# A change to a kernel

A Trainium2 kernel in raw Bass. Each change is traced through the code before it is run; then its result is given, and at the end why.

## The inputs

From the reference program:

~~~python
kernel_name = 'mk_vit_tower_d1_tok_img768_r4_f95233'
~~~

The reference program's inputs, by name, type and shape:

~~~text
x: float32 [64, 3, 96, 96]
L0_tok_proj_w: float32 [192, 768]
L0_tok_proj_b: float32 [192]
L0_tok_cls_token: float32 [1, 1, 192]
L0_tok_pos_embedding: float32 [1, 37, 192]
L0_attn_W_lin: float32 [576, 192]
L0_attn_b_lin: float32 [576]
L0_attn_conv_w: float32 [576, 1, 3]
L0_attn_conv_b: float32 [576]
L0_attn_W_out: float32 [192, 192]
L0_attn_b_out: float32 [192]
L0_attn_h_param: float32 [2, 192, 512]
L0_attn_win_b: float32 [1, 192, 1]
L0_attn_alphas: float32 [1, 192, 1]
L0_attn_Bmat: float32 [2, 1, 192, 1]
L0_ffn_weights_in: float32 [21, 192]
L0_ffn_weights_out: float32 [21, 192]
~~~

## The kernel

This version passes the check below. Parts that the changes do not touch are left out, as marked.

~~~python
from contextlib import ExitStack
import numpy as np
import concourse.bass as bass
from concourse import mybir
F32 = mybir.dt.float32
ALU = mybir.AluOpType
ACT = mybir.ActivationFunctionType
AX_X = mybir.AxisListType.X
IMAGES = 64
CHANNELS_IN, SIDE, PATCH = 3, 96, 16
PATCHES = (SIDE // PATCH) ** 2
SEQ = PATCHES + 1
POS = 40
TILE_IMAGES = 3
ROWS = TILE_IMAGES * POS
TILES = -(-IMAGES // TILE_IMAGES)
SLOTS = TILES * TILE_IMAGES
D = 192
KDIM = CHANNELS_IN * PATCH * PATCH
KCH = KDIM // 128
GROUPS = 3
DG = D // GROUPS
ORDERS = 2
ZC = (ORDERS + 1) * D
ZCH = [(c, min(128, ZC - c)) for c in range(0, ZC, 128)]
EPS = 1e-5
MAXLEN = 512
NODES = 21
TREE = 31
BATCH = 4
# ... lines 31 to 38 stand in the diff
            return ctx.enter_context(nc.sbuf_tensor(name, shape, F32))
        def sem(name):
            return ctx.enter_context(nc.semaphore(name))
        bank = [ctx.enter_context(nc.psum_tensor(f"bank{i}", [128, 512], F32)) for i in range(8)]
        ident_sb = sb("ident_sb", [128, 128])
        groupsum_sb = sb("groupsum_sb", [ROWS, ROWS])
        wproj_sb = sb("wproj_sb", [128, KCH, D])
        posb_sb = sb("posb_sb", [ROWS, 2, D])
        pos_sb = sb("pos_sb", [ROWS, D])
# ... lines 48 to 54 stand in the diff
        tconst_sb = sb("tconst_sb", [ROWS, 3, POS])
        neghalf = sb("neghalf", [ROWS, BATCH])
        xbuf = sb("xbuf", [128, BATCH, KCH * ROWS])
        h = sb("h", [ROWS, TILES, D])
        u = sb("u", [ROWS, 2 * BATCH, D])
        stats = sb("stats", [ROWS, 2, 6])
        mv = sb("mv", [ROWS, TILES, 2])
        vareps = sb("vareps", [ROWS, BATCH])
# ... lines 63 to 69 stand in the diff
        stage = sb("stage", [ROWS, BATCH, GROUPS, ORDERS + 1, DG])
        X3 = sb("X3", [ROWS, SLOTS, ORDERS + 1, DG])
        toep = [sb(f"toep{i}", [ROWS, DG, ROWS]) for i in range(ORDERS)]
        filt1 = sb("filt1", [ROWS, DG, POS])
        prep = toep[1][:, :, :].rearrange("p a b -> p (a b)").rearrange("p (n a b) -> p n a b", n=3, b=POS)
        hfilt, env = prep[:, 0:2], prep[:, 2]
# ... lines 76 to 84 stand in the diff
        def part(n):
            used[0] += n
            return tflat[:, used[0] - n:used[0]]
        act_ = [part(len(ts) * NODES).rearrange("p (t n) -> p t n", n=NODES) for ts in HALVES]
        sgn = [part(len(ts) * 15).rearrange("p (t n) -> p t n", n=15) for ts in HALVES]
        reach = [part(len(ts) * (TREE + 1)).rearrange("p (t n) -> p t n", n=TREE + 1) for ts in HALVES]
        coef = [part(len(ts) * (TREE + 1)).rearrange("p (t n) -> p t n", n=TREE + 1) for ts in HALVES]
        q = [part(len(ts) * 8).rearrange("p (t n) -> p t n", n=8) for ts in HALVES]
        last = [part(len(ts) * 6).rearrange("p (t n) -> p t n", n=6) for ts in HALVES]
        sums = [part(len(ts) * 2).rearrange("p (t n) -> p t n", n=2) for ts in HALVES]
# ... lines 95 to 100 stand in the diff
        ones_ready = sem("ones_ready")
        pos_ready = sem("pos_ready")
        tok_ready = sem("tok_ready")
        h_ready = sem("h_ready")
        st_ready = sem("st_ready")
        mv_ready = sem("mv_ready")
        ve_ready = sem("ve_ready")
        rstd_ready = sem("rstd_ready")
        u_ready = sem("u_ready")
        uT_ready = sem("uT_ready")
        uT_copied = sem("uT_copied")
        z_ready = sem("z_ready")
        tap2_ready = sem("tap2_ready")
        tap1_ready = sem("tap1_ready")
        zc_ready = sem("zc_ready")
        xs_ready = sem("xs_ready")
        v_ready = sem("v_ready")
        max_ready = sem("max_ready")
        exp_ready = sem("exp_ready")
        rsum_ready = sem("rsum_ready")
        gate_ready = sem("gate_ready")
        vtok_ready = sem("vtok_ready")
        moved = [sem(f"moved{k}") for k in range(2)]
        env_raw = sem("env_raw")
        env_exp = sem("env_exp")
        filt_step = sem("filt_step")
        norm_sum = sem("norm_sum")
        norm_all = sem("norm_all")
        norm_fix = sem("norm_fix")
        rnorm_ready = sem("rnorm_ready")
        toep_zero = sem("toep_zero")
        toep_in = [sem(f"toep_in{i}") for i in range(ORDERS)]
# ... lines 133 to 135 left out
        wout_ready = sem("wout_ready")
        vT_ready = sem("vT_ready")
        vT_copied = sem("vT_copied")
        o_ready = sem("o_ready")
# ... lines 140 to 143 left out
        rstd2_ready = sem("rstd2_ready")
        n2_ready = sem("n2_ready")
        n2T_ready = sem("n2T_ready")
        n2T_copied = sem("n2T_copied")
# ... lines 148 to 153 left out
        ffn_ready = sem("ffn_ready")
        out_ready = sem("out_ready")
        stored = sem("stored")
# ... lines 157 to 163 stand in the diff
            sp.dma_start(wproj_sb[:, :, :], wproj).then_inc(w_first, 16)
            def load(t):
                if t >= BATCH:
                    sp.wait_ge(tok_ready, t - BATCH + 1)
# ... lines 168 to 188 stand in the diff
                t0, s0 = 2 * p, (2 * p) % BATCH
                for j in range(TILE_IMAGES):
                    for g in range(GROUPS):
                        sp.dma_start(
                            X3[g * POS:(g + 1) * POS, TILE_IMAGES * t0 + j:TILE_IMAGES * (t0 + 1) + j + 1:TILE_IMAGES]
                            .rearrange("p b a d -> p b (a d)"),
                            stage[j * POS:(j + 1) * POS, s0:s0 + 2, g].rearrange("p t a d -> p t (a d)"),
                        ).then_inc(moved[p % 2], 16)
            def place(i):
                sp.wait_ge(filt_step, 9)
                sp.wait_ge(toep_zero, i + 1)
                src = hfilt[:, 0] if i == 0 else filt1[:, :, :]
# ... lines 201 to 214 stand in the diff
                sp.dma_start(out[:, 2 * p:2 * p + 2, :], h[:, 2 * p:2 * p + 2, :]).then_inc(stored, 16)
            sp.wait_ge(stored, 16 * len(PAIRS))
# ... lines 217 to 223 stand in the diff
                return nc.gpsimd.tensor_tensor(o, a, b, ALU.add)
            full = [ROWS, DG, POS]
            def over_pos(ap):
# ... lines 227 to 230 left out
            mult(env, over_pos(hpar_sb[:, 0]), over_ch(tconst_sb[:, 0])).then_inc(env_raw, 1)
            nc.gpsimd.memset(toep[0][:, :, :], 0.0).then_inc(toep_zero, 1)
            def rsqrt(g, var, mv_sem, ve_sem, out_sem):
                ts = STEPS[g]
                pool.wait_ge(mv_sem, ts[-1] + 1)
                nc.gpsimd.tensor_scalar(vareps[:, 0:len(ts)], mv[:, ts[0]:ts[-1] + 1, 1], EPS, None, ALU.add).then_inc(ve_sem, 1)
                pool.wait_ge(ve_sem, g + 1)
                nc.gpsimd.tensor_tensor(rstd[:, ts[0]:ts[-1] + 1], vareps[:, 0:len(ts)], neghalf[:, 0:len(ts)],
                                        ALU.pow).then_inc(out_sem, 1)
            pool.wait_ge(const_ready, 2)
# ... lines 241 to 243 left out
            add(env, env, over_pos(hpar_sb[:, 1])).then_inc(filt_step, 1)
            pool.wait_ge(filt_step, 1)
            mult(hfilt[:, 0], hfilt[:, 0], env).then_inc(filt_step, 1)
            mult(hfilt[:, 1], hfilt[:, 1], env).then_inc(filt_step, 1)
            def softmax_scale(t):
                pool.wait_ge(exp_ready, 2 * t + 2)
                pool.wait_ge(rsum_ready, t + 1)
                for i in range(ORDERS):
                    s = stage[:, t % BATCH, :, i, :]
                    ins = nc.gpsimd.tensor_scalar(s, s, rsum[:, t, i:i + 1], None, ALU.mult)
                ins.then_inc(gate_ready, 1)
            for g in range(len(STEPS)):
# ... lines 256 to 259 left out
                if g == 1:
                    pool.wait_ge(rnorm_ready, 1)
                    mult(hfilt[:, 0], hfilt[:, 0], over_ch(rnorm[:, 0])).then_inc(filt_step, 1)
                    mult(hfilt[:, 1], hfilt[:, 1], over_ch(rnorm[:, 1])).then_inc(filt_step, 1)
                if g == 2:
                    mult(env, over_pos(hpar_sb[:, 2]), over_ch(tconst_sb[:, 2])).then_inc(filt_step, 1)
                    pool.wait_ge(filt_step, 6)
                    add(hfilt[:, 0], hfilt[:, 0], env).then_inc(filt_step, 1)
                    pool.wait_ge(filt_step, 7)
                    mult(env, over_pos(hpar_sb[:, 3]), over_ch(tconst_sb[:, 2])).then_inc(filt_step, 1)
                    pool.wait_ge(filt_step, 8)
                    add(filt1[:, :, :], hfilt[:, 1], env).then_inc(filt_step, 1)
            pool.wait_ge(toep_in[0], 16 * GROUPS)
            pool.wait_ge(filt_step, 9)
# ... lines 274 to 277 left out
        def _(act):
            def evac_T(src, pair, ready, copied, dstA, dstB):
                act.wait_ge(ready, pair + 1)
                c = (2 * pair % BATCH) * ROWS
                nc.scalar.copy(dstA[:, c:c + 2 * ROWS], src[0:128, 0:2 * ROWS]).then_inc(copied, 1)
# ... lines 283 to 323 stand in the diff
            def gelu(k):
                act.wait_ge(logit_ready, k + 1)
                n = len(HALVES[k])
                nc.scalar.activation(act_[k], bank[3 if k == 0 else 6][0:ROWS, 0:n * NODES].rearrange("p (t n) -> p t n", n=NODES),
                                     ACT.Gelu).then_inc(gelu_ready, 1)
            def c_evac(g):
                act.wait_ge(cT_ready, g + 1)
                if g:
                    act.wait_ge(ffn_ready, 2 * g)
                n = len(STEPS[g]) * ROWS
                nc.scalar.copy(coefT[:, 0:n], bank[7][0:NODES, 0:n]).then_inc(cT_copied, 1)
            for g in range(len(STEPS)):
                for t in STEPS[g]:
# ... lines 337 to 351 stand in the diff
                return nc.vector.tensor_tensor(o, a, b, op)
            nc.vector.memset(uTB[64:65, :], 1.0).then_inc(ones_ready, 1)
            dve.wait_ge(w_first, 32)
            tt(pos_sb[:, :], posb_sb[:, 0], posb_sb[:, 1], ALU.add).then_inc(pos_ready, 1)
            dve.wait_ge(pos_ready, 1)
            def moments(t, h_sem, st_sem, mv_sem):
                dve.wait_ge(h_sem, t + 1)
# ... lines 359 to 425 stand in the diff
                    dve.wait_ge(y_ready, n + 1)
                    gate = X3[:, 0:IMAGES, i, k * BLK:(k + 1) * BLK].rearrange("p b d -> p d b")
                    v = X3[:, 0:IMAGES, ORDERS, k * BLK:(k + 1) * BLK].rearrange("p b d -> p d b")
                    y = bank[[0, 1, 4, 5][n % 4]][0:ROWS, :].rearrange("p (d b) -> p d b", d=BLK)
                    tt(ytmp[n % 2], y, gate, ALU.mult).then_inc(gated, 1)
                    dve.wait_ge(gated, n + 1)
                    tt(v, v, ytmp[n % 2], ALU.add).then_inc(v_added, 1)
                    n += 1
            def residual(ts):
                for t in ts:
                    dve.wait_ge(o_ready, t + 1)
                    tt(h[:, t], bank[4 + t % 2][0:ROWS, 0:D], h[:, t], ALU.add).then_inc(h2_ready, 1)
                    moments(t, h2_ready, st2_ready, mv2_ready)
            steps = [0]
            def link(ins):
                ins.then_inc(tree, 1)
                steps[0] += 1
                dve.wait_ge(tree, steps[0])
            def walk(k):
                ts = HALVES[k]
                a, s, r, c, qq = act_[k], sgn[k], reach[k], coef[k], q[k]
                dve.wait_ge(gelu_ready, k + 1)
                logits = bank[3 if k == 0 else 6][0:ROWS, 0:len(ts) * NODES].rearrange("p (t n) -> p t n", n=NODES)
                link(nc.vector.tensor_scalar(s, logits[:, :, 0:15], 0.0, None, ALU.is_gt))
                nc.vector.tensor_copy(r[:, :, 2:3], s[:, :, 0:1])
                nc.vector.tensor_scalar(r[:, :, 1:2], s[:, :, 0:1], -1.0, 1.0, ALU.mult, ALU.add)
                link(tt(c[:, :, 2:3], a[:, :, 0:1], s[:, :, 0:1], ALU.mult))
                link(tt(c[:, :, 1:2], a[:, :, 0:1], c[:, :, 2:3], ALU.subtract))
                for lo, hi in ((1, 3), (3, 7), (7, 15)):
                    w = hi - lo
                    right = slice(2 * lo + 2, 2 * hi + 1, 2)
                    left = slice(2 * lo + 1, 2 * hi, 2)
                    tt(r[:, :, right], r[:, :, lo:hi], s[:, :, lo:hi], ALU.mult)
                    link(tt(qq[:, :, 0:w], r[:, :, lo:hi], a[:, :, lo:hi], ALU.mult))
                    tt(r[:, :, left], r[:, :, lo:hi], r[:, :, right], ALU.subtract)
                    link(tt(c[:, :, right], qq[:, :, 0:w], s[:, :, lo:hi], ALU.mult))
                    link(tt(c[:, :, left], qq[:, :, 0:w], c[:, :, right], ALU.subtract))
                nl = NODES - 1
                nc.vector.tensor_reduce(sums[k][:, :, 0:1], c[:, :, nl:TREE], AX_X, ALU.add)
                link(nc.vector.tensor_reduce(sums[k][:, :, 1:2], r[:, :, nl:TREE], AX_X, ALU.add))
                link(nc.vector.tensor_copy(r[:, :, nl:nl + 1], sums[k][:, :, 1:2]))
                link(tt(last[k], r[:, :, 15:NODES], a[:, :, 15:NODES], ALU.mult))
                link(nc.vector.tensor_reduce(sums[k][:, :, 1:2], last[k], AX_X, ALU.add))
                link(tt(sums[k][:, :, 0:1], sums[k][:, :, 0:1], sums[k][:, :, 1:2], ALU.add))
# ... lines 470 to 557 stand in the diff
                n_pairs = len([p for p in range(len(PAIRS)) if p % 2 == k])
                pe.wait_ge(moved[k], 16 * MOVES * n_pairs)
            n = 0
            for i in range(ORDERS):
                pe.wait_ge(toep_in[i], 16 * GROUPS)
                for k in range(NBLK):
# ... lines 564 to 567 left out
                    for j in range(BLK):
                        d = k * BLK + j
                        ins = mm(bank[[0, 1, 4, 5][n % 4]][0:ROWS, j * IMAGES:(j + 1) * IMAGES], toep[i][:, d, :],
                                 X3[:, 0:IMAGES, ORDERS, d], start=True, stop=True)
# ... lines 572 to 610 stand in the diff
                for n_, t in enumerate(ts):
                    ins = nc.tensor.transpose(bank[7][0:NODES, n_ * ROWS:(n_ + 1) * ROWS],
                                              coef[half][:, t - HALVES[half][0], 0:NODES], ident_sb[0:ROWS, 0:ROWS])
                ins.then_inc(cT_ready, 1)
# ... lines 615 to 624 stand in the diff
                    ins.then_inc(ffn_ready, 1)
            for g, ts in enumerate(STEPS):
                for t in ts:
                    v_turn(t)
                    if t:
                        project(t - 1)
                if g == len(STEPS) - 1:
# ... lines 632 to 641 stand in the diff
    a = {k: np.asarray(v) for k, v in i.items()}
    side = SIDE // PATCH
    f = np.float32
# ... lines 645 to 647 left out
    xT = x.reshape(TILES, ROWS, KCH, 128).transpose(0, 3, 2, 1).reshape(TILES, 128, KCH * ROWS)
    wproj = a["L0_tok_proj_w"].T.reshape(KCH, 128, D).transpose(1, 0, 2)
    posb = np.zeros((TILE_IMAGES, POS, 2, D), f)
# ... lines 651 to 653 left out
    wl = a["L0_attn_W_lin"].T
    wlinB = np.zeros((65, ZC), f)
    wlinB[:64], wlinB[64] = wl[128:], a["L0_attn_b_lin"]
# ... lines 657 to 665 stand in the diff
    unused = np.ones((GROUPS, POS, POS), f)
    diag = np.zeros((GROUPS, POS, POS), f)
    t = (np.arange(MAXLEN, dtype=f) / f(MAXLEN - 1)).astype(f)
# ... lines 669 to 673 left out
    tconst = np.stack([tau, unused, diag], 2).reshape(ROWS, 3, POS)
    hpar = np.zeros((GROUPS, POS, 4, DG), f)
# ... lines 676 to 678 left out
        hpar[:, :, 2 + o] = a["L0_attn_Bmat"][o].reshape(GROUPS, 1, DG)
    groupsum = np.tile(np.eye(POS, dtype=f), (GROUPS, GROUPS))
    wi = np.zeros((256, NODES), f)
# ... lines 682 to 688 stand in the diff
    from concourse.bass_utils import run_bass_kernel_spmd
    nc = bacc.Bacc("TRN2", target_bir_lowering=False, num_devices=1)
    arrays, args = {}, []
# ... lines 692 to 698 left out
    rows = r.results[0]["out_rows"].reshape(TILE_IMAGES, POS, TILES, D).transpose(2, 0, 1, 3)
    return rows.reshape(SLOTS, POS, D)[:IMAGES, :SEQ]
~~~

## The check

Each version is built for the chip and then run in the instruction-level simulator with its race detector on. The run must end, and the outputs must be finite and agree with the reference within bounds. A version can fail by a data race, a semaphore race, a deadlock, NaN or inf, wrong values, a read of memory that it has not written, or a refusal by the build. The simulator fills memory that was never written with NaN and refuses most reads of bytes that still belong to an earlier tile.

## Change 1, to the kernel above

~~~diff
--- before.py
+++ after.py
@@ -31,8 +31,9 @@
 STEPS = [list(range(t, min(t + BATCH, TILES))) for t in range(0, TILES, BATCH)]
 BLK = 8
 NBLK = DG // BLK
-HALVES = [STEPS[0] + STEPS[1] + STEPS[2], STEPS[3] + STEPS[4] + STEPS[5]]
-def build(nc, xT, wproj, posb, wlinA, wlinB, convw, wout, hraw, hpar, tconst, ident, groupsum, wffi, wffo, out):
+LATE = 4
+HALVES = [sum(STEPS[:LATE], []), sum(STEPS[LATE:], [])]
+def build(nc, xT, wproj, posb, wlinA, wlinB, convw, woutA, woutB, hraw, hpar, tconst, ident, groupsum, wffi, wffo, out):
     ctx = ExitStack()
     with ctx:
         def sb(name, shape):
@@ -48,7 +49,8 @@
         wlinA_sb = sb("wlinA_sb", [128, ZC])
         wlinB_sb = sb("wlinB_sb", [65, ZC])
         convw_sb = sb("convw_sb", [128, len(ZCH), 4])
-        wout_sb = sb("wout_sb", [65, GROUPS, D])
+        woutA_sb = sb("woutA_sb", [128, D])
+        woutB_sb = sb("woutB_sb", [65, D])
         wffi_sb = sb("wffi_sb", [128, 2, NODES])
         wffo_sb = sb("wffo_sb", [NODES, D])
         hpar_sb = sb("hpar_sb", [ROWS, 4, DG])
@@ -63,7 +65,7 @@
         rstd = sb("rstd", [ROWS, TILES])
         uTA = sb("uTA", [128, BATCH * ROWS])
         uTB = sb("uTB", [65, BATCH * ROWS])
-        zc = sb("zc", [128, len(ZCH), BATCH * ROWS])
+        zc = sb("zc", [128, 2, len(ZCH), BATCH * ROWS])
         nmax = sb("nmax", [ROWS, TILES, ORDERS])
         esum = sb("esum", [ROWS, TILES, ORDERS])
         rsum = sb("rsum", [ROWS, TILES, ORDERS])
@@ -76,9 +78,10 @@
         norm = sb("norm", [ROWS, ORDERS, POS])
         rnorm = sb("rnorm", [ROWS, ORDERS, POS])
         xflat = xbuf[:, :, :].rearrange("p a b -> p (a b)")
-        zflat = zc[:, :, :].rearrange("p a b -> p (a b)")
+        zflat = zc[:, 0].rearrange("p a b -> p (a b)")
         ytmp = [zflat[0:ROWS, k * 512:(k + 1) * 512].rearrange("p (a b) -> p a b", a=BLK) for k in range(2)]
-        VT = [xflat[0:65, k * 360:(k + 1) * 360] for k in range(2)]
+        vTA = [xflat[:, k * ROWS:(k + 1) * ROWS] for k in range(2)]
+        vTB = [xflat[0:65, (2 + k) * ROWS:(3 + k) * ROWS] for k in range(2)]
         n2TA, n2TB = uTA, uTB
         tflat = toep[0][:, :, :].rearrange("p a b -> p (a b)")
         used = [0]
@@ -95,6 +98,7 @@
         coefT = toep[1][:, :, :].rearrange("p a b -> p (a b)")[0:NODES, 0:BATCH * ROWS]
         w_first = sem("w_first")
         w_rest = sem("w_rest")
+        w_late = sem("w_late")
         w_filt = sem("w_filt")
         x_in = [sem(f"x_in{k}") for k in range(BATCH)]
         const_ready = sem("const_ready")
@@ -157,7 +161,13 @@
         PAIRS = [[ts[k], ts[k + 1]] for ts in STEPS for k in range(0, len(ts), 2)]
         MOVES = GROUPS * TILE_IMAGES
         def f_bank(p):
-            return bank[3] if p < 6 else bank[p % 2]
+            return bank[(3, 0, 1, 4)[p % 4]]
+        def v_bank(t):
+            return bank[1 if t % 2 else 7]
+        def xs_bank(t):
+            return bank[3 if t % 2 else 6]
+        def tok_bank(t):
+            return bank[t % 2 if t < 2 * BATCH else 0]
         block = ctx.enter_context(nc.Block())
         @block.sync
         def _(sp):
@@ -168,21 +178,19 @@
                 sp.dma_start(xbuf[:, t % BATCH, :], xT[t]).then_inc(x_in[t % BATCH], 16)
             load(0)
             sp.dma_start(posb_sb[:, :, :], posb).then_inc(w_first, 16)
-            sp.dma_start(ident_sb[:, :], ident).then_inc(w_rest, 16)
             for t in STEPS[0][1:]:
                 load(t)
+            for dst, src in ((ident_sb[:, :], ident), (wlinA_sb[:, :], wlinA), (wlinB_sb[:, :], wlinB),
+                             (convw_sb[:, :, :], convw)):
+                sp.dma_start(dst, src).then_inc(w_rest, 16)
             sp.dma_start(hpar_sb[:, :, :], hpar).then_inc(w_filt, 16)
             sp.dma_start(tconst_sb[:, :, :], tconst).then_inc(w_filt, 16)
-            for dst, src in ((wlinA_sb[:, :], wlinA), (wlinB_sb[:, :], wlinB), (convw_sb[:, :, :], convw)):
-                sp.dma_start(dst, src).then_inc(w_rest, 16)
-            for t in STEPS[1][:1]:
+            for t in STEPS[1]:
                 load(t)
             sp.dma_start(hfilt, hraw).then_inc(w_filt, 16)
-            for dst, src in ((groupsum_sb[:, :], groupsum), (wout_sb[:, :, :], wout),
+            for dst, src in ((groupsum_sb[:, :], groupsum), (woutA_sb[:, :], woutA), (woutB_sb[:, :], woutB),
                              (wffi_sb[:, :, :], wffi), (wffo_sb[:, :], wffo)):
-                sp.dma_start(dst, src).then_inc(w_rest, 16)
-            for t in STEPS[1][1:]:
-                load(t)
+                sp.dma_start(dst, src).then_inc(w_late, 16)
             def move(p):
                 sp.wait_ge(gate_ready, 2 * p + 2)
                 sp.wait_ge(vtok_ready, 2 * p + 2)
@@ -201,14 +209,15 @@
                 for g in range(GROUPS):
                     a, b = g * POS, (g + 1) * POS
                     sp.dma_start(toep[i][a:b, :, a:b], src[a:b]).then_inc(toep_in[i], 16)
-            for g in range(len(STEPS)):
+            for g in range(len(STEPS) + 1):
                 if g + 2 < len(STEPS):
                     for t in STEPS[g + 2]:
                         load(t)
-                if g == 4:
+                if g == 5:
                     place(0)
-                for k in range(0, len(STEPS[g]), 2):
-                    move(STEPS[g][k] // 2)
+                if g:
+                    for k in range(0, len(STEPS[g - 1]), 2):
+                        move(STEPS[g - 1][k] // 2)
             place(1)
             for p in range(len(PAIRS)):
                 sp.wait_ge(out_ready, p + 1)
@@ -217,7 +226,7 @@
         @block.gpsimd
         def _(pool):
             nc.gpsimd.memset(neghalf[:, :], -0.5).then_inc(const_ready, 1)
-            nc.gpsimd.memset(zc[:, :, :], 0.0).then_inc(const_ready, 1)
+            nc.gpsimd.memset(zc[:, :, :, :], 0.0).then_inc(const_ready, 1)
             def mult(o, a, b):
                 return nc.gpsimd.tensor_tensor(o, a, b, ALU.mult)
             def add(o, a, b):
@@ -283,41 +292,47 @@
                 nc.scalar.copy(dstB[0:64, c:c + 2 * ROWS], src[0:64, 2 * ROWS:4 * ROWS]).then_inc(copied, 1)
             act.wait_ge(env_raw, 1)
             nc.scalar.activation(env, env, ACT.Exp).then_inc(env_exp, 1)
-            act.wait_ge(w_rest, 16 * 8)
+            act.wait_ge(w_rest, 16 * 4)
             act.wait_ge(const_ready, 2)
-            nz = 0
-            for g, ts in enumerate(STEPS):
-                if g:
-                    act.wait_ge(z_ready, 5 * g)
-                for p in (ts[0] // 2, ts[-1] // 2)[:len(ts) // 2]:
+            def last_tap(g, c):
+                n = len(ZCH) * g + c
+                m, imgs = ZCH[c][1], len(STEPS[g]) * TILE_IMAGES
+                act.wait_ge(z_ready, n + 1)
+                if g >= 2 and c == 0:
+                    act.wait_ge(v_ready, STEPS[g - 1][0])
+                dst = zc[0:m, g % 2, c, 0:imgs * POS].rearrange("p (b l) -> p b l", l=POS)[:, :, 0:SEQ]
+                src = bank[4 + n % 2][0:m, 0:imgs * SEQ].rearrange("p (b l) -> p b l", l=SEQ)
+                nc.scalar.activation(dst, src, ACT.Identity, bias=convw_sb[0:m, c, 3:4],
+                                     scale=convw_sb[0:m, c, 2:3]).then_inc(tap2_ready, 1)
+            def exponentials(t):
+                act.wait_ge(max_ready, t + 1)
+                if t >= BATCH:
+                    p = (t - BATCH) // 2
+                    act.wait_ge(moved[p % 2], 16 * MOVES * (p // 2 + 1))
+                for i in range(ORDERS):
+                    nc.scalar.activation(
+                        stage[:, t % BATCH, :, i, :],
+                        xs_bank(t)[0:ROWS, i * D:(i + 1) * D].rearrange("p (g d) -> p g d", g=GROUPS),
+                        ACT.Exp, bias=nmax[:, t, i:i + 1], accum_out=esum[:, t, i:i + 1]).then_inc(exp_ready, 1)
+            def u_evac(g):
+                for p in range(STEPS[g][0] // 2, STEPS[g][-1] // 2 + 1):
                     evac_T(bank[2], p, uT_ready, uT_copied, uTA, uTB)
-                imgs = len(ts) * TILE_IMAGES
-                for c, (c0, m) in enumerate(ZCH):
-                    act.wait_ge(z_ready, nz + 1)
-                    if g and c == 0:
-                        act.wait_ge(v_ready, ts[0])
-                    dst = zc[0:m, c, 0:imgs * POS].rearrange("p (b l) -> p b l", l=POS)[:, :, 0:SEQ]
-                    src = bank[4 + nz % 2][0:m, 0:imgs * SEQ].rearrange("p (b l) -> p b l", l=SEQ)
-                    nc.scalar.activation(dst, src, ACT.Identity, bias=convw_sb[0:m, c, 3:4],
-                                         scale=convw_sb[0:m, c, 2:3]).then_inc(tap2_ready, 1)
-                    nz += 1
-                for t in ts:
-                    act.wait_ge(max_ready, t + 1)
-                    if t >= BATCH:
-                        p = (t - BATCH) // 2
-                        act.wait_ge(moved[p % 2], 16 * MOVES * (p // 2 + 1))
-                    for i in range(ORDERS):
-                        nc.scalar.activation(
-                            stage[:, t % BATCH, :, i, :],
-                            bank[3 if t % 2 else 6][0:ROWS, i * D:(i + 1) * D].rearrange("p (g d) -> p g d", g=GROUPS),
-                            ACT.Exp, bias=nmax[:, t, i:i + 1], accum_out=esum[:, t, i:i + 1]).then_inc(exp_ready, 1)
+            u_evac(0)
+            for g in range(len(STEPS) + 1):
+                for c in range(len(ZCH)):
+                    if g < len(STEPS):
+                        last_tap(g, c)
+                    if g and 1 <= c <= len(STEPS[g - 1]):
+                        exponentials(STEPS[g - 1][c - 1])
+                if g + 1 < len(STEPS):
+                    u_evac(g + 1)
             def vT_evac(t):
                 act.wait_ge(vT_ready, t + 1)
                 if t >= 2:
                     act.wait_ge(o_ready, t - 1)
-                dst = VT[t % 2][0:64, :].rearrange("p (g j l) -> p j g l", g=GROUPS, j=TILE_IMAGES)
-                src = bank[t % 2][0:64, 0:3 * ROWS].rearrange("p (j g l) -> p j g l", g=GROUPS, j=TILE_IMAGES)
-                nc.scalar.copy(dst, src).then_inc(vT_copied, 1)
+                src = bank[t % 2][0:64, 0:3 * ROWS].rearrange("p (j g l) -> p g j l", g=GROUPS, j=TILE_IMAGES)
+                for g, dst in enumerate((vTA[t % 2][0:64], vTA[t % 2][64:128], vTB[t % 2][0:64])):
+                    nc.scalar.copy(dst.rearrange("p (j l) -> p j l", j=TILE_IMAGES), src[:, g]).then_inc(vT_copied, 1)
             def n2_evac(g):
                 for p in range(STEPS[g][0] // 2, STEPS[g][-1] // 2 + 1):
                     evac_T(bank[2], p, n2T_ready, n2T_copied, n2TA, n2TB)
@@ -337,15 +352,12 @@
                     vT_evac(t)
                 if g >= 1:
                     n2_evac(g - 1)
-                if g == 3:
+                if g == LATE:
                     gelu(0)
-                if g == 5:
-                    for gg in range(3):
-                        c_evac(gg)
-            n2_evac(5)
+            n2_evac(len(STEPS) - 1)
             gelu(1)
-            for gg in range(3, 6):
-                c_evac(gg)
+            for g in range(len(STEPS)):
+                c_evac(g)
         @block.vector
         def _(dve):
             def tt(o, a, b, op):
@@ -359,67 +371,84 @@
                 nc.vector.bn_stats(stats[:, t % 2], h[:, t]).then_inc(st_sem, 1)
                 dve.wait_ge(st_sem, t + 1)
                 nc.vector.bn_aggr(mv[:, t], stats[:, t % 2]).then_inc(mv_sem, 1)
-            def embed(g):
-                for t in STEPS[g]:
-                    dve.wait_ge(tok_ready, t + 1)
-                    tt(h[:, t], bank[t % 2][0:ROWS, 0:D], pos_sb[:, :], ALU.add).then_inc(h_ready, 1)
-                    moments(t, h_ready, st_ready, mv_ready)
-            def normalise(g, rstd_sem, out_sem):
-                dve.wait_ge(rstd_sem, g + 1)
-                for t in STEPS[g]:
+            def embed(t):
+                dve.wait_ge(tok_ready, t + 1)
+                tt(h[:, t], tok_bank(t)[0:ROWS, 0:D], pos_sb[:, :], ALU.add).then_inc(h_ready, 1)
+                moments(t, h_ready, st_ready, mv_ready)
+            def normalise(ts, rstd_sem, out_sem):
+                for t in ts:
+                    dve.wait_ge(rstd_sem, t // BATCH + 1)
                     nc.vector.tensor_scalar(u[:, t % (2 * BATCH)], h[:, t], mv[:, t, 0:1], rstd[:, t:t + 1],
                                             ALU.subtract, ALU.mult).then_inc(out_sem, 1)
-            embed(0)
-            normalise(0, rstd_ready, u_ready)
-            embed(1)
-            normalise(1, rstd_ready, u_ready)
-            nz = 0
-            for g, ts in enumerate(STEPS):
-                imgs = len(ts) * TILE_IMAGES
-                for c, (c0, m) in enumerate(ZCH):
-                    dst = zc[0:m, c, 0:imgs * POS].rearrange("p (b l) -> p b l", l=POS)
-                    src = bank[4 + nz % 2][0:m, 0:imgs * SEQ].rearrange("p (b l) -> p b l", l=SEQ)
-                    dve.wait_ge(tap2_ready, nz + 1)
-                    nc.vector.scalar_tensor_tensor(dst[:, :, 1:SEQ], src[:, :, 0:SEQ - 1], convw_sb[0:m, c, 1:2],
-                                                   dst[:, :, 1:SEQ], ALU.mult, ALU.add).then_inc(tap1_ready, 1)
-                    dve.wait_ge(tap1_ready, nz + 1)
-                    nc.vector.scalar_tensor_tensor(dst[:, :, 2:SEQ], src[:, :, 0:SEQ - 2], convw_sb[0:m, c, 0:1],
-                                                   dst[:, :, 2:SEQ], ALU.mult, ALU.add).then_inc(zc_ready, 1)
-                    nz += 1
-                if g + 2 < len(STEPS):
-                    embed(g + 2)
-                for t in ts:
-                    dve.wait_ge(xs_ready, t + 1)
-                    nc.vector.tensor_reduce(nmax[:, t, :],
-                                            bank[3 if t % 2 else 6][0:ROWS, 0:2 * D].rearrange("p (a d) -> p a d", a=2),
-                                            AX_X, ALU.max, negate=True).then_inc(max_ready, 1)
-                    dve.wait_ge(v_ready, t + 1)
-                    if t >= BATCH:
-                        p = (t - BATCH) // 2
-                        dve.wait_ge(moved[p % 2], 16 * MOVES * (p // 2 + 1))
-                    tt(stage[:, t % BATCH, :, ORDERS, :],
-                       bank[7][0:ROWS, 0:D].rearrange("p (g d) -> p g d", g=GROUPS),
-                       u[:, t % (2 * BATCH)].rearrange("p (g d) -> p g d", g=GROUPS), ALU.add).then_inc(vtok_ready, 1)
-                    dve.wait_ge(exp_ready, 2 * t + 2)
-                    nc.vector.reciprocal(rsum[:, t, :], esum[:, t, :]).then_inc(rsum_ready, 1)
-                if g + 2 < len(STEPS):
-                    dve.wait_ge(vtok_ready, ts[-1] + 1)
-                    normalise(g + 2, rstd_ready, u_ready)
-                if g == 0:
-                    dve.wait_ge(filt_step, 3)
-                    nc.vector.tensor_reduce(norm[:, :, :], hfilt.rearrange("p i d l -> p i l d"), AX_X, ALU.add,
-                                            apply_absolute_value=True).then_inc(norm_sum, 1)
-                if g == 1:
+            def first_taps(g, c):
+                n = len(ZCH) * g + c
+                m, imgs = ZCH[c][1], len(STEPS[g]) * TILE_IMAGES
+                dst = zc[0:m, g % 2, c, 0:imgs * POS].rearrange("p (b l) -> p b l", l=POS)
+                src = bank[4 + n % 2][0:m, 0:imgs * SEQ].rearrange("p (b l) -> p b l", l=SEQ)
+                dve.wait_ge(tap2_ready, n + 1)
+                nc.vector.scalar_tensor_tensor(dst[:, :, 1:SEQ], src[:, :, 0:SEQ - 1], convw_sb[0:m, c, 1:2],
+                                               dst[:, :, 1:SEQ], ALU.mult, ALU.add).then_inc(tap1_ready, 1)
+                dve.wait_ge(tap1_ready, n + 1)
+                nc.vector.scalar_tensor_tensor(dst[:, :, 2:SEQ], src[:, :, 0:SEQ - 2], convw_sb[0:m, c, 0:1],
+                                               dst[:, :, 2:SEQ], ALU.mult, ALU.add).then_inc(zc_ready, 1)
+            def maxima_and_v(t):
+                dve.wait_ge(xs_ready, t + 1)
+                nc.vector.tensor_reduce(nmax[:, t, :], xs_bank(t)[0:ROWS, 0:2 * D].rearrange("p (a d) -> p a d", a=2),
+                                        AX_X, ALU.max, negate=True).then_inc(max_ready, 1)
+                dve.wait_ge(v_ready, t + 1)
+                if t >= BATCH:
+                    p = (t - BATCH) // 2
+                    dve.wait_ge(moved[p % 2], 16 * MOVES * (p // 2 + 1))
+                tt(stage[:, t % BATCH, :, ORDERS, :], v_bank(t)[0:ROWS, 0:D].rearrange("p (g d) -> p g d", g=GROUPS),
+                   u[:, t % (2 * BATCH)].rearrange("p (g d) -> p g d", g=GROUPS), ALU.add).then_inc(vtok_ready, 1)
+            def inverse_sums(t):
+                dve.wait_ge(exp_ready, 2 * t + 2)
+                nc.vector.reciprocal(rsum[:, t, :], esum[:, t, :]).then_inc(rsum_ready, 1)
+            def at(g, k):
+                return STEPS[g][k:k + 1] if 0 <= g < len(STEPS) and k >= 0 else []
+            for t in STEPS[0]:
+                embed(t)
+            normalise(STEPS[0], rstd_ready, u_ready)
+            for t in STEPS[1]:
+                embed(t)
+            for g in range(len(STEPS) + 1):
+                if g == 2:
                     dve.wait_ge(norm_all, 1)
                     tt(norm[:, :, :], bank[3][0:ROWS, 2 * D:2 * D + 2 * POS].rearrange("p (i l) -> p i l", i=2),
                        tconst_sb[:, 1].unsqueeze(1).broadcast_to([ROWS, ORDERS, POS]), ALU.add).then_inc(norm_fix, 1)
                     dve.wait_ge(norm_fix, 1)
                     nc.vector.reciprocal(rnorm[:, :, :], norm[:, :, :]).then_inc(rnorm_ready, 1)
-            for g in range(GROUPS):
-                tt(wout_sb[0:DG, g, g * DG:(g + 1) * DG], wout_sb[0:DG, g, g * DG:(g + 1) * DG],
-                   ident_sb[0:DG, 0:DG], ALU.add).then_inc(wout_ready, 1)
+                for c in range(len(ZCH)):
+                    if g < len(STEPS):
+                        first_taps(g, c)
+                    for t in at(g - 1, c - 2):
+                        inverse_sums(t)
+                    for t in at(g + 1, c - 1):
+                        if t >= 2 * BATCH:
+                            dve.wait_ge(vtok_ready, t - 2 * BATCH + 1)
+                        if c < len(ZCH) - 1:
+                            normalise([t], rstd_ready, u_ready)
+                    for t in at(g + 2, c) if c < 3 else []:
+                        embed(t)
+                    for t in at(g - 1, c - 1):
+                        maxima_and_v(t)
+                for t in at(g + 1, 3):
+                    if t >= 2 * BATCH:
+                        dve.wait_ge(vtok_ready, t - 2 * BATCH + 1)
+                    normalise([t], rstd_ready, u_ready)
+                for t in at(g - 1, 3):
+                    inverse_sums(t)
+                for t in at(g + 2, 3):
+                    embed(t)
+                if g == 0:
+                    dve.wait_ge(filt_step, 3)
+                    nc.vector.tensor_reduce(norm[:, :, :], hfilt.rearrange("p i d l -> p i l d"), AX_X, ALU.add,
+                                            apply_absolute_value=True).then_inc(norm_sum, 1)
+            dve.wait_ge(w_late, 16 * 5)
+            tt(woutA_sb[:, 0:128], woutA_sb[:, 0:128], ident_sb[:, :], ALU.add).then_inc(wout_ready, 1)
+            tt(woutB_sb[0:64, 128:D], woutB_sb[0:64, 128:D], ident_sb[0:64, 0:64], ALU.add).then_inc(wout_ready, 1)
             for k in range(2):
-                nc.vector.memset(VT[k][64:65, :], 1.0).then_inc(wout_ready, 1)
+                nc.vector.memset(vTB[k][64:65, :], 1.0).then_inc(wout_ready, 1)
             n = 0
             for i in range(ORDERS):
                 for k in range(NBLK):
@@ -470,88 +499,101 @@
                 link(nc.vector.scalar_tensor_tensor(c[:, :, nl:nl + 1], a[:, :, nl:nl + 1], 5.0,
                                                     sums[k][:, :, 0:1], ALU.mult, ALU.add))
                 nc.vector.memset(c[:, :, 0:1], 0.0).then_inc(coef_ready, 1)
-            def finish(k):
-                for p in range(HALVES[k][0] // 2, HALVES[k][-1] // 2 + 1):
-                    dve.wait_ge(ffn_ready, p + 1)
-                    tt(h[:, 2 * p:2 * p + 2].rearrange("p t d -> p (t d)"), f_bank(p)[0:ROWS, 0:2 * D],
-                       h[:, 2 * p:2 * p + 2].rearrange("p t d -> p (t d)"), ALU.add).then_inc(out_ready, 1)
             for g in range(len(STEPS)):
                 residual(STEPS[g][:1])
                 if g >= 1:
                     if g >= 3:
                         dve.wait_ge(n2T_ready, STEPS[g - 3][-1] // 2 + 1)
-                    normalise(g - 1, rstd2_ready, n2_ready)
+                    normalise(STEPS[g - 1], rstd2_ready, n2_ready)
                 residual(STEPS[g][1:])
-                if g == 3:
-                    walk(0)
-            normalise(5, rstd2_ready, n2_ready)
-            finish(0)
+            normalise(STEPS[-1], rstd2_ready, n2_ready)
+            walk(0)
             walk(1)
-            finish(1)
+            for p in range(len(PAIRS)):
+                dve.wait_ge(ffn_ready, p + 1)
+                tt(h[:, 2 * p:2 * p + 2].rearrange("p t d -> p (t d)"), f_bank(p)[0:ROWS, 0:2 * D],
+                   h[:, 2 * p:2 * p + 2].rearrange("p t d -> p (t d)"), ALU.add).then_inc(out_ready, 1)
         @block.tensor
         def _(pe):
             mm = nc.tensor.matmul
-            def embed(g):
-                for t in STEPS[g]:
-                    pe.wait_ge(x_in[t % BATCH], 16 * (t // BATCH + 1))
-                    if t >= 2:
-                        pe.wait_ge(h_ready, t - 1)
-                    for c in range(KCH):
-                        ins = mm(bank[t % 2][0:ROWS, 0:D], xbuf[:, t % BATCH, c * ROWS:(c + 1) * ROWS],
-                                 wproj_sb[:, c, :], start=(c == 0), stop=(c == KCH - 1))
-                    ins.then_inc(tok_ready, 1)
-            def turn(g, src_sem, ready, copied):
-                for p in range(STEPS[g][0] // 2, STEPS[g][-1] // 2 + 1):
-                    pe.wait_ge(src_sem, 2 * p + 2)
-                    if p:
-                        pe.wait_ge(copied, 2 * p)
-                    for k in range(2):
-                        s = u[:, (2 * p + k) % (2 * BATCH), :]
-                        nc.tensor.transpose(bank[2][0:128, k * ROWS:(k + 1) * ROWS], s[:, 0:128], ident_sb[0:ROWS, 0:ROWS])
-                    for k in range(2):
-                        s = u[:, (2 * p + k) % (2 * BATCH), :]
-                        ins = nc.tensor.transpose(bank[2][0:64, (2 + k) * ROWS:(3 + k) * ROWS], s[:, 128:D],
-                                                  ident_sb[0:ROWS, 0:ROWS])
-                    ins.then_inc(ready, 1)
+            def embed(t):
+                pe.wait_ge(x_in[t % BATCH], 16 * (t // BATCH + 1))
+                if t >= 2 * BATCH:
+                    pe.wait_ge(h_ready, t)
+                elif t >= 2:
+                    pe.wait_ge(h_ready, t - 1)
+                for c in range(KCH):
+                    ins = mm(tok_bank(t)[0:ROWS, 0:D], xbuf[:, t % BATCH, c * ROWS:(c + 1) * ROWS],
+                             wproj_sb[:, c, :], start=(c == 0), stop=(c == KCH - 1))
+                ins.then_inc(tok_ready, 1)
+            def turn(p, src_sem, ready, copied):
+                pe.wait_ge(src_sem, 2 * p + 2)
+                if p:
+                    pe.wait_ge(copied, 2 * p)
+                for k in range(2):
+                    s = u[:, (2 * p + k) % (2 * BATCH), :]
+                    nc.tensor.transpose(bank[2][0:128, k * ROWS:(k + 1) * ROWS], s[:, 0:128], ident_sb[0:ROWS, 0:ROWS])
+                for k in range(2):
+                    s = u[:, (2 * p + k) % (2 * BATCH), :]
+                    ins = nc.tensor.transpose(bank[2][0:64, (2 + k) * ROWS:(3 + k) * ROWS], s[:, 128:D],
+                                              ident_sb[0:ROWS, 0:ROWS])
+                ins.then_inc(ready, 1)
+            def in_project(g, c):
+                n = len(ZCH) * g + c
+                (c0, m), imgs = ZCH[c], len(STEPS[g]) * TILE_IMAGES
+                pe.wait_ge(uT_copied, STEPS[g][-1] + 1)
+                if n >= 2:
+                    pe.wait_ge(zc_ready, n - 1)
+                dst = bank[4 + n % 2][0:m, 0:imgs * SEQ].rearrange("p (b l) -> p b l", l=SEQ)
+                for w, src, rows, a in ((wlinA_sb, uTA, 128, True), (wlinB_sb, uTB, 65, False)):
+                    rhs = src[0:rows, 0:imgs * POS].rearrange("p (b l) -> p b l", l=POS)[:, :, 0:SEQ]
+                    ins = mm(dst, w[0:rows, c0:c0 + m], rhs, start=a, stop=not a)
+                ins.then_inc(z_ready, 1)
+            def turn_back(t):
+                g = t // BATCH
+                pe.wait_ge(zc_ready, len(ZCH) * (g + 1))
+                if t >= 2:
+                    pe.wait_ge(exp_ready, 2 * (t - 1))
+                    pe.wait_ge(vtok_ready, t - 1)
+                if t == BATCH + 1:
+                    pe.wait_ge(norm_fix, 1)
+                cols = slice((t % BATCH) * ROWS, (t % BATCH + 1) * ROWS)
+                for c in range(3):
+                    ins = nc.tensor.transpose(xs_bank(t)[0:ROWS, c * 128:(c + 1) * 128], zc[:, g % 2, c, cols], ident_sb[:, :])
+                ins.then_inc(xs_ready, 1)
+                nc.tensor.transpose(v_bank(t)[0:ROWS, 0:128], zc[:, g % 2, 3, cols], ident_sb[:, :])
+                nc.tensor.transpose(v_bank(t)[0:ROWS, 128:D], zc[0:64, g % 2, 4, cols],
+                                    ident_sb[0:64, 0:64]).then_inc(v_ready, 1)
+            def at(g, k):
+                return STEPS[g][k:k + 1] if 0 <= g < len(STEPS) and k >= 0 else []
             pe.wait_ge(w_first, 32)
-            embed(0)
-            embed(1)
-            pe.wait_ge(w_rest, 16 * 8)
+            for t in STEPS[0]:
+                embed(t)
+            for t in STEPS[1]:
+                embed(t)
+            pe.wait_ge(w_rest, 16 * 4)
             pe.wait_ge(const_ready, 2)
             pe.wait_ge(ones_ready, 1)
-            nz = 0
-            for g, ts in enumerate(STEPS):
-                turn(g, u_ready, uT_ready, uT_copied)
-                imgs = len(ts) * TILE_IMAGES
-                pe.wait_ge(uT_copied, ts[-1] + 1)
-                for c, (c0, m) in enumerate(ZCH):
-                    if nz >= 2:
-                        pe.wait_ge(zc_ready, nz - 1)
-                    dst = bank[4 + nz % 2][0:m, 0:imgs * SEQ].rearrange("p (b l) -> p b l", l=SEQ)
-                    for w, src, rows, a in ((wlinA_sb, uTA, 128, True), (wlinB_sb, uTB, 65, False)):
-                        rhs = src[0:rows, 0:imgs * POS].rearrange("p (b l) -> p b l", l=POS)[:, :, 0:SEQ]
-                        ins = mm(dst, w[0:rows, c0:c0 + m], rhs, start=a, stop=not a)
-                    ins.then_inc(z_ready, 1)
-                    nz += 1
-                if g + 2 < len(STEPS):
-                    embed(g + 2)
-                pe.wait_ge(zc_ready, nz)
-                for t in ts:
-                    b = bank[3 if t % 2 else 6]
-                    if t >= 2:
-                        pe.wait_ge(exp_ready, 2 * (t - 1))
-                    cols = slice((t % BATCH) * ROWS, (t % BATCH + 1) * ROWS)
-                    for c in range(3):
-                        ins = nc.tensor.transpose(b[0:ROWS, c * 128:(c + 1) * 128], zc[:, c, cols], ident_sb[:, :])
-                    ins.then_inc(xs_ready, 1)
-                    if t >= 1:
-                        pe.wait_ge(vtok_ready, t)
-                    nc.tensor.transpose(bank[7][0:ROWS, 0:128], zc[:, 3, cols], ident_sb[:, :])
-                    nc.tensor.transpose(bank[7][0:ROWS, 128:D], zc[0:64, 4, cols],
-                                        ident_sb[0:64, 0:64]).then_inc(v_ready, 1)
-                if g == 0:
+            for p in range(2):
+                turn(p, u_ready, uT_ready, uT_copied)
+            for g in range(len(STEPS) + 1):
+                for c in range(len(ZCH)):
+                    if g < len(STEPS):
+                        in_project(g, c)
+                    for t in at(g - 1, c - 1):
+                        turn_back(t)
+                    for t in at(g + 2, c) if c < 3 else []:
+                        embed(t)
+                for t in at(g + 1, 0):
+                    turn(t // 2, u_ready, uT_ready, uT_copied)
+                for t in at(g + 2, 3):
+                    embed(t)
+                for t in at(g + 1, 2):
+                    turn(t // 2, u_ready, uT_ready, uT_copied)
+                if g == 1:
                     pe.wait_ge(norm_sum, 1)
-                    pe.wait_ge(exp_ready, 2 * len(ts))
+                    pe.wait_ge(w_late, 16 * 5)
+                    pe.wait_ge(exp_ready, 2 * BATCH)
                     mm(bank[3][0:ROWS, 2 * D:2 * D + 2 * POS], groupsum_sb[:, :],
                        norm[:, :, :].rearrange("p i l -> p (i l)"), start=True, stop=True).then_inc(norm_all, 1)
             for k in range(2):
@@ -572,39 +614,36 @@
                     ins.then_inc(y_ready, 1)
                     n += 1
             pe.wait_ge(v_added, n)
-            pe.wait_ge(wout_ready, 5)
+            pe.wait_ge(wout_ready, 4)
             def v_turn(t):
                 if t >= 2:
-                    pe.wait_ge(vT_copied, t - 1)
+                    pe.wait_ge(vT_copied, 3 * (t - 1))
                 for j in range(TILE_IMAGES):
                     ins = nc.tensor.transpose(bank[t % 2][0:64, j * ROWS:(j + 1) * ROWS],
                                               X3[:, TILE_IMAGES * t + j, ORDERS, :], ident_sb[0:ROWS, 0:ROWS])
                 ins.then_inc(vT_ready, 1)
             def project(t):
-                pe.wait_ge(vT_copied, t + 1)
+                pe.wait_ge(vT_copied, 3 * (t + 1))
                 if t >= 2:
                     pe.wait_ge(h2_ready, t - 1)
-                for g in range(GROUPS):
-                    rows = 65 if g == 0 else 64
-                    w = VT[t % 2][0:rows, g * ROWS:(g + 1) * ROWS]
-                    ins = mm(bank[4 + t % 2][0:ROWS, 0:D], w, wout_sb[0:rows, g, :],
-                             start=(g == 0), stop=(g == GROUPS - 1))
-                ins.then_inc(o_ready, 1)
+                mm(bank[4 + t % 2][0:ROWS, 0:D], vTA[t % 2], woutA_sb[:, :], start=True, stop=False)
+                mm(bank[4 + t % 2][0:ROWS, 0:D], vTB[t % 2], woutB_sb[:, :], start=False, stop=True).then_inc(o_ready, 1)
             def logits(g):
-                turn(g, n2_ready, n2T_ready, n2T_copied)
+                for p in range(STEPS[g][0] // 2, STEPS[g][-1] // 2 + 1):
+                    turn(p, n2_ready, n2T_ready, n2T_copied)
                 pe.wait_ge(n2T_copied, STEPS[g][-1] + 1)
-                half = 0 if g < 3 else 1
+                half = 0 if g < LATE else 1
                 for t in STEPS[g]:
                     o = (t - HALVES[half][0]) * NODES
                     dst = bank[3 if half == 0 else 6][0:ROWS, o:o + NODES]
                     c = (t % BATCH) * ROWS
                     mm(dst, n2TA[:, c:c + ROWS], wffi_sb[:, 0, :], start=True, stop=False)
                     ins = mm(dst, n2TB[0:64, c:c + ROWS], wffi_sb[0:64, 1, :], start=False, stop=True)
-                if g in (2, 5):
+                if g in (LATE - 1, len(STEPS) - 1):
                     ins.then_inc(logit_ready, 1)
             def tree_out(g):
                 ts = STEPS[g]
-                half = 0 if g < 3 else 1
+                half = 0 if g < LATE else 1
                 pe.wait_ge(coef_ready, half + 1)
                 if g:
                     pe.wait_ge(cT_copied, g)
@@ -615,10 +654,8 @@
                 pe.wait_ge(cT_copied, g + 1)
                 for k in range(0, len(ts), 2):
                     p = ts[k] // 2
-                    if p < 6 and p:
-                        pe.wait_ge(out_ready, p)
-                    if p >= 8:
-                        pe.wait_ge(out_ready, p - 1)
+                    if p >= 4:
+                        pe.wait_ge(out_ready, p - 3)
                     for m in range(2):
                         ins = mm(f_bank(p)[0:ROWS, m * D:(m + 1) * D], coefT[:, (k + m) * ROWS:(k + m + 1) * ROWS],
                                  wffo_sb[:, :], start=True, stop=True)
@@ -632,10 +669,8 @@
                     project(TILES - 1)
                 if g >= 1:
                     logits(g - 1)
-            for g in range(3):
-                tree_out(g)
-            logits(5)
-            for g in range(3, len(STEPS)):
+            logits(len(STEPS) - 1)
+            for g in range(len(STEPS)):
                 tree_out(g)
 _SHAPE_OUT = [ROWS, TILES, D]
 def _laid_out(i):
@@ -657,9 +692,9 @@
     cw = np.zeros((len(ZCH) * 128, 4), f)
     cw[:ZC, 0:3], cw[:ZC, 3] = a["L0_attn_conv_w"][:, 0], a["L0_attn_conv_b"]
     convw = cw.reshape(len(ZCH), 128, 4).transpose(1, 0, 2)
-    wout = np.zeros((65, GROUPS, D), f)
-    wout[:64] = a["L0_attn_W_out"].T.reshape(GROUPS, DG, D).transpose(1, 0, 2)
-    wout[64, 0] = a["L0_attn_b_out"]
+    wo = a["L0_attn_W_out"].T
+    woutB = np.zeros((65, D), f)
+    woutB[:64], woutB[64] = wo[128:], a["L0_attn_b_out"]
     hraw = np.zeros((GROUPS, POS, ORDERS, DG, POS), f)
     hp = a["L0_attn_h_param"][:, :, :SEQ].reshape(ORDERS, GROUPS, DG, SEQ).transpose(1, 0, 2, 3)
     tau = np.zeros((GROUPS, POS, POS), f)
@@ -682,7 +717,7 @@
     wi[:D] = a["L0_ffn_weights_in"].T
     wffi = wi.reshape(2, 128, NODES).transpose(1, 0, 2)
     return dict(xT=xT, wproj=wproj, posb=posb.reshape(ROWS, 2, D), wlinA=wl[:128], wlinB=wlinB, convw=convw,
-                wout=wout, hraw=hraw.reshape(ROWS, ORDERS, DG, POS), hpar=hpar.reshape(ROWS, 4, DG), tconst=tconst,
+                woutA=wo[:128], woutB=woutB, hraw=hraw.reshape(ROWS, ORDERS, DG, POS), hpar=hpar.reshape(ROWS, 4, DG), tconst=tconst,
                 ident=np.eye(128, dtype=f), groupsum=groupsum, wffi=wffi, wffo=a["L0_ffn_weights_out"])
 def kernel(**inputs):
     import concourse.bacc as bacc
~~~

### Trace

1. Hunks in diff order:
 - `LATE = 4`; `HALVES` becomes 16 and 6 tiles; `build` takes woutA and woutB.
 - `wout_sb` is replaced by `woutA_sb` [128,192] and `woutB_sb` [65,192].
 - `zc` gains a dimension of 2; `zflat` is its first half; `VT` becomes `vTA`/`vTB` in xbuf; new semaphore `w_late`.
 - Bank helpers: `f_bank` (3,0,1,4), `v_bank` 1/7, `xs_bank` 3/6, `tok_bank` 0/1 and then only 0.
 - SP: weight loads reordered over `w_rest` (4) and `w_late` (5); moves run one step late; `place(0)` at g == 5.
 - Pool: the memset covers the larger zc.
 - ACT: last taps interleaved with the previous step's exponentials; `vT_evac` in three copies; gelu and c_evac moved.
 - DVE: first taps, inverse sums, normalise, embed and maxima interleaved; new wout additions; one finish loop.
 - PE: the same interleaving; two-matmul projection; tree outputs at the end.
 - Host: layouts for woutA and woutB.

2. Constants. TILES = 22, STEPS = [0-3],[4-7],[8-11],[12-15],[16-19],[20,21]. ZC = 576, so `ZCH` has five entries, c = 0..4. There are 11 pairs.

3. Does SBUF still fit? Growth is 9600 B for zc, less 2304 B for wout, plus 1536 B, so 8832 B. The sum per partition: constants and weights up to neghalf 16584; xbuf 11520; h 16896; u 6144; stats, mv, vareps and rstd 328; uTA and uTB 3840; zc 19200; nmax, esum and rsum 528; stage 9216; X3 50688; toep 61440; filt1 10240; norm and rnorm 640. The total is 207264 B. The Trainium skill gives about 208 KiB usable, which leaves about 5,600 B.

4. Are the load counts right? `w_rest` receives ident, wlinA, wlinB and convw, 64, and both waiters use `16 * 4`. `w_late` receives groupsum, woutA, woutB, wffi and wffo, 80, and both waiters use `16 * 5`. DVE reads ident and convw after `tap2_ready`, which ACT raises only after its own `w_rest` wait. These counts agree.

5. SP startup. `load(4)`..`load(7)` wait for tok_ready 1..4, which PE gives from tiles 0..3 after `w_first` 32. hraw follows them. Nothing PE or DVE needs to embed tiles 0..3 stands behind these waits. The printed lines do not show Pool's `w_filt` waits.

6. Prologue. DVE runs embed(0..3), normalise(0..3) and embed(4..7). PE embeds the same tiles with `pe.wait_ge(h_ready, t - 1)` in banks 0 and 1, then turns pairs 0 and 1. ACT runs `u_evac(0)`. u_ready reaches 4, uT_copied 4.

7. Iteration g = 0. PE issues in_project(0,c) into banks 4 and 5; from n = 2 it waits `zc_ready, n - 1`. ACT `last_tap(0,c)` writes `zc[.., 0, c]`, then DVE `first_taps(0,c)` adds to it. On DVE, `at(-1, ...)` is empty, so no inverse sum or maximum is issued. `at(1, c - 1)` gives tiles 4..7, below 8, so there is no vtok wait. Tiles 4..6 are normalised at c = 1..3 and tile 7 in the tail. embed(8..11) also passes: tile 8 uses bank 0 after `h_ready` 8. At the end vtok_ready is 0.

8. Could `u_evac(1)` overwrite uTA under in_project(0,4)? It comes after `last_tap(0,4)`, which waits for z_ready 5, the last matmul reading uTA. That line closes the question.

9. Iteration g = 1 on DVE. At c = 0: first_taps(1,0), then embed(12). The maximum for `at(0, -1)` is empty. At c = 1 the body runs in this order:
 - `first_taps(1, 1)`;
 - `for t in at(g - 1, c - 2)`: k = -1, empty;
 - `for t in at(g + 1, c - 1)`: `at(2, 0)` = [8]. Since 8 >= 2 * BATCH, it issues `dve.wait_ge(vtok_ready, t - 2 * BATCH + 1)`, which is vtok_ready >= 1;
 - normalise([8]) into u slot 0;
 - embed(13);
 - `for t in at(g - 1, c - 1)`: `at(0, 0)` = [0], `maxima_and_v(0)`.

10. Who can raise vtok_ready to 1 before that wait? The only printed increment is `.then_inc(vtok_ready, 1)` on the stage addition in `maxima_and_v`, on this same vector program. The first call is tile 0, three items later in the same c = 1 body. The wait protects u slot 0, which `maxima_and_v(0)` reads, and stands before that read in program order. The Vector queue is strict FIFO by the Trainium skill, so the addition cannot pass the wait.

11. Can another engine release it? SP, PE and ACT only wait on vtok_ready or never touch it. Pool's printed lines raise gate_ready, filt_step, rstd and others, never vtok_ready; it is DVE's token of its own stage write. With vtok_ready at 0, DVE stays at this wait.

12. Does the situation spread? PE reaches turn_back(0), which writes banks 6 and 7 and raises xs_ready, but DVE never reaches the maximum, so max_ready stays 0. ACT stops in `exponentials(0)` at `max_ready` 1. PE stops once it needs zc_ready from taps not issued. SP stops at `move(0)`, which needs gate_ready 2 and vtok_ready 2. Everything waits.

13. The same pattern recurs on later trips: c = 2 waits for 2 with tile 1's addition still ahead, and c = 4 waits for 4 ahead of tile 3. The tail wait for `at(g + 1, 3)` would have been satisfied. The stop at g = 1, c = 1 comes before any of these.

14. Remaining places. Bank 3: the norm matmul waits for exp_ready 8, and turn_back(5) waits for norm_fix. wout_ready gets 2 + 2 = 4. vT_copied counts 3 per tile, matching 3(t-1) and 3(t+1). The logits use 336 columns of bank 3 and 126 of bank 6. The three copies put channel g*64+d on the right row, 64 partitions from 0 or 64. `f_bank` repeats every four pairs with `out_ready, p - 3`. None of these is reached.

15. Weighing. The self-wait on DVE is fixed by program order and holds on every schedule; no earlier race was found in the prologue or in iteration 0. The forecast is a deadlock at DVE's vtok_ready >= 1 wait before `normalise([8])`, in iteration g = 1, c = 1.

Verdict before the run: it deadlocks (chance of passing: 3 in 100).

### Result

The version deadlocked.

~~~text
DeadlockException: Deadlock detected!
simulate(): machine quiescent with 42 timeline(s) still parked — deadlock:
  core 0 I-1793: parked on SemWait { wait: SyncWait { sync_type: semaphore, id: 112, ant_name: Some("h_ready"), wait_mode: sem_ge_imm, wait_value: Some(14), wait_reg: None }, receive_overhead_ns: 29 }
  core 0 I-286: parked on SemWait { wait: SyncWait { sync_type: semaphore, id: 127, ant_name: Some("exp_ready"), wait_mode: sem_ge_imm, wait_value: Some(2), wait_reg: None }, receive_overhead_ns: 8 }
  core 0 I-455: parked on SemWait { wait: SyncWait { sync_type: semaphore, id: 126, ant_name: Some("max_ready"), wait_mode: sem_ge_imm, wait_value: Some(1), wait_reg: None }, receive_overhead_ns: 8 }
[cut]
~~~

## Trying a fix

Steps 9 and 10 found this fault. In the cut message, h_ready 14 is PE's `embed(14)`, max_ready 1 ACT's `exponentials(0)`; both need DVE lines behind its self-wait. The maximum and v addition must precede the wait; dropping the wait would unguard u. Step 13's repeats share the loop.

~~~diff
--- before.py
+++ after.py
@@ -424,4 +424,6 @@
                     for t in at(g - 1, c - 2):
                         inverse_sums(t)
+                    for t in at(g - 1, c - 1):
+                        maxima_and_v(t)
                     for t in at(g + 1, c - 1):
                         if t >= 2 * BATCH:
@@ -431,6 +433,4 @@
                     for t in at(g + 2, c) if c < 3 else []:
                         embed(t)
-                    for t in at(g - 1, c - 1):
-                        maxima_and_v(t)
                 for t in at(g + 1, 3):
                     if t >= 2 * BATCH:
~~~

Tile t - 8 is the tile whose v addition now comes just before the wait, so each wait has its increment ahead of it and u stays guarded. PE issues `turn_back` before the matching `embed`, which fits the new order. No count or space changes. The remaining risk is the later code that was never reached, and Pool's left-out lines, which likely issue `rsqrt(g + 2, ...)` before that step's softmax; the other order would deadlock again. Chance of passing: 80 in 100.

The patched version passed the check.

The run confirms that this order ends the deadlock, with outputs in bounds; it was not run on a chip. The patch cures the fault: the u-slot guard stays. The `normalise` and `embed` of a c now queue behind `maxima_and_v`. At c = 4 the wait still guards no `normalise`; the tail repeats it. Pool's left-out lines are not printed, but the pass rules out the order that the forecast feared: with all of step 0's softmax ahead of `rsqrt(2, ...)`, `normalise([8])` would wait for `rstd_ready` 3 while Pool waited in `softmax_scale(0)` for `rsum_ready` 1, raised by `inverse_sums(0)`, which stands later on DVE.

## Why change 1 failed

The rule: on one in-order queue, a wait must not stand ahead of the only increment that satisfies it. It comes from the code's program order and the strict FIFO that the Trainium skill gives VectorE. Before the change, `dve.wait_ge(vtok_ready, ts[-1] + 1)` stood after the loop over `ts` that raised the count. A chip would hang too (not run).

The trace in hindsight. The trace's forecast was right, and by the real cause: steps 9 to 11 decided it.

Step 12 is false in "PE stops once it needs zc_ready from taps not issued". `first_taps(1, 1)` precedes the blocked wait, so `zc_ready` reaches 7, while `in_project(1, 2)` needs 6. PE goes on to `embed(14)` and parks there.

The passing run of the patched version bears out the closed doubts of step 14. Step 11 judged Pool by its printed lines alone; the deadlock and the passing repair fit its reading that the left-out ones do not raise `vtok_ready`.

To carry over. When separate loops are interleaved into one engine's pipeline, check in every trip where a wait is active that the increment it needs is not issued later on that same in-order queue.
